# A change to a kernel

A Trainium2 kernel in Tile for eight cores. Each change is traced through the code before it is run; then its result is given, and at the end why.

## The inputs

From the reference program:

~~~python
kernel_name = 'mk_seq_preln_d1_jaxref_r4_aba6a8'
~~~

The reference program's inputs, by name, type and shape, before any split over the cores:

~~~text
L0_attn_x: bfloat16 [8, 1024, 256]
L0_attn_gamma: bfloat16 [256]
L0_attn_Wq: bfloat16 [256, 1024]
L0_attn_Wkv: bfloat16 [256, 2048]
L0_attn_W_bilinear: bfloat16 [16, 64, 64]
L0_attn_Wo: bfloat16 [1024, 256]
L0_ffn_ln1_g: bfloat16 [256]
L0_ffn_ln1_b: bfloat16 [256]
L0_ffn_w1: bfloat16 [1024, 256]
L0_ffn_b1: bfloat16 [1024]
L0_ffn_ln2_g: bfloat16 [1024]
L0_ffn_ln2_b: bfloat16 [1024]
L0_ffn_w2: bfloat16 [256, 1024]
L0_ffn_b2: bfloat16 [256]
~~~

## The kernel

This version passes the check below. Lines that stand in the diff are not repeated here, as marked.

~~~python
import numpy as np
import concourse.bass as bass
import concourse.tile as tile
from concourse import mybir
FP32 = mybir.dt.float32
FP16 = mybir.dt.float16
BF16 = mybir.dt.bfloat16
ACT = mybir.ActivationFunctionType
ALU = mybir.AluOpType
AX = mybir.AxisListType
N = 1024
DIM = 256
NT = 8
NP = 8
EPS = 1e-5
def input_shard_spec():
    return {"L0_attn_x": (("core_a", "core_b", "hbm"), None, None)}
def _tables():
    d = 64
    theta = (1.0 / np.float32(10000.0) ** (np.arange(0, d, 2, dtype=np.float32) / np.float32(d))).astype(np.float32)
    fr = np.arange(N, dtype=np.float32)[:, None] * theta[None, :]
    emb = np.concatenate([fr, fr], axis=-1).astype(np.float32)
    c, s = np.cos(emb).T, np.sin(emb).T
    idx = np.arange(64)
    sgn = np.where(idx % 2 == 0, -1.0, 1.0)[:, None]
# ... lines 26 to 32 stand in the diff
    nc = tc.nc
    I = {k[3:]: v[tuple(slice(None) for _ in v.shape)] for k, v in ins.items()}
    out = outs[0]
    tab_np, sgn_np = _tables()
    tab_d = nc.inline_tensor(tab_np, name="rope_tab")
    sgn_d = nc.inline_tensor(sgn_np, name="row_sign")
    eye_d = nc.inline_tensor(np.eye(128, dtype=np.float16), name="eye16")
    from contextlib import ExitStack
    with ExitStack() as st:
        cp = st.enter_context(tc.sbuf_pool(name="const", bufs=1))
        wp = st.enter_context(tc.sbuf_pool(name="work", bufs=2))
# ... lines 44 to 53 stand in the diff
        wkv = cp.tile([128, 2, 2048], BF16, name="wkv")
        nc.sync.dma_start(out=wkv[:], in_=I["attn_Wkv"].rearrange("(c p) n -> p c n", p=128))
        nc.scalar.dma_start(out=wq[:], in_=I["attn_Wq"].rearrange("(c p) n -> p c n", p=128))
        ident = cp.tile([128, 128], FP16, name="ident")
        nc.gpsimd.dma_start(out=ident[:], in_=eye_d[:, :])
        vecs = cp.tile([128, 6, 2], BF16, name="vecs")
        nc.gpsimd.dma_start(out=vecs[:, 0, :], in_=I["attn_gamma"].rearrange("(c p) -> p c", p=128), allow_slow_non_contiguous=True)
        tab = cp.tile([128, 3, 1024], FP16, name="tab")
        nc.gpsimd.dma_start(out=tab[:], in_=tab_d[:, :, :])
        sgn = cp.tile([128, 1], FP32, name="sgn")
        nc.gpsimd.dma_start(out=sgn[:], in_=sgn_d[:, :])
        bd = cp.tile([128, NP, 128], BF16, name="bd")
        bdp = cp.tile([128, NP, 128], BF16, name="bdp")
        nc.gpsimd.memset(bd[:], 0.0)
        nc.gpsimd.memset(bdp[:], 0.0)
        W = I["attn_W_bilinear"]
        for par in range(2):
            o = 64 * par
            wv_ = W[par::2].rearrange("q d e -> d q e")
            nc.sync.dma_start(out=bd[o:o + 64, :, o:o + 64], in_=wv_)
            nc.sync.dma_start(out=bdp[o:o + 64:2, :, o:o + 64], in_=wv_[1::2])
            nc.sync.dma_start(out=bdp[o + 1:o + 64:2, :, o:o + 64], in_=wv_[0::2])
        wo = cp.tile([128, 8, DIM], BF16, name="wo")
        nc.sync.dma_start(out=wo[:], in_=I["attn_Wo"].rearrange("(c p) n -> p c n", p=128))
        nc.gpsimd.dma_start(out=vecs[:, 1, :], in_=I["ffn_ln1_g"].rearrange("(c p) -> p c", p=128), allow_slow_non_contiguous=True)
        nc.gpsimd.dma_start(out=vecs[:, 2, :], in_=I["ffn_ln1_b"].rearrange("(c p) -> p c", p=128), allow_slow_non_contiguous=True)
        hv = cp.tile([128, 3, 8], BF16, name="hv")
        nc.gpsimd.dma_start(out=hv[:, 0, :], in_=I["ffn_b1"].rearrange("(c p) -> p c", p=128), allow_slow_non_contiguous=True)
        nc.gpsimd.dma_start(out=hv[:, 1, :], in_=I["ffn_ln2_g"].rearrange("(c p) -> p c", p=128), allow_slow_non_contiguous=True)
# ... lines 83 to 149 stand in the diff
                    for c in range(2):
                        nc.tensor.matmul(ps[:, i, :], xnT[:, c, t * 128:(t + 1) * 128],
# ... lines 152 to 335 stand in the diff
~~~

## The check

Each version is built for the chip and then run in the instruction-level simulator with its race detector on. The run must end, and the outputs must be finite and agree with the reference within bounds. A version can fail by a data race, a semaphore race, a deadlock, NaN or inf, wrong values, a read of memory that it has not written, or a refusal by the build. The simulator fills memory that was never written with NaN and refuses most reads of bytes that still belong to an earlier tile. Tile gives a tile its slot at its first write; tiles of one tag take their slots in the order in which the code first writes them, while other ready work may be reordered; a deadlock over slots is found when the kernel is built.

## Change 1, to the kernel above

~~~diff
--- before.py
+++ after.py
@@ -26,7 +26,8 @@
     cos2 = np.concatenate([c, c], 0)
     sin_signed = np.concatenate([s * sgn] * 2, 0)
     sin_partner = np.concatenate([s[idx ^ 1]] * 2, 0)
-    tab = np.stack([cos2, sin_signed, sin_partner], 1).astype(np.float16)
+    perm = (np.arange(128)[None, :] * 8 + np.arange(8)[:, None]).reshape(-1)
+    tab = np.stack([cos2, sin_signed, sin_partner], 1)[:, :, perm].astype(np.float16)
     col = np.where(np.arange(128) % 2 == 0, 1.0, -1.0).astype(np.float32)[:, None]
     return tab, col
 def kernel(tc, ins, outs):
@@ -44,10 +45,11 @@
         dp = st.enter_context(tc.tile_pool(name="dram", bufs=1, space=bass.MemoryType.DRAM))
         psS = st.enter_context(tc.psum_pool(name="psS", bufs=3))
         psM = st.enter_context(tc.psum_pool(name="psM", bufs=2))
+        held = [0]
         def mtile(shape, dt=FP32):
             return psM.tile(shape, dt, name="m", tag="m")
         x_sb = cp.tile([128, NT, DIM], BF16, name="x_sb")
-        xv = I["attn_x"][0].rearrange("(t p) d -> p t d", p=128)
+        xv = I["attn_x"][0].rearrange("(p t) d -> p t d", p=128)
         nc.sync.dma_start(out=x_sb[:, 0:4], in_=xv[:, 0:4])
         nc.scalar.dma_start(out=x_sb[:, 4:8], in_=xv[:, 4:8])
         wq = cp.tile([128, 2, 1024], BF16, name="wq")
@@ -83,67 +85,80 @@
         nc.gpsimd.dma_start(out=hv[:, 2, :], in_=I["ffn_ln2_b"].rearrange("(c p) -> p c", p=128), allow_slow_non_contiguous=True)
         b2bc = cp.tile([128, DIM], BF16, name="b2bc")
         nc.gpsimd.dma_start(out=b2bc[:], in_=I["ffn_b2"].partition_broadcast(128))
-        vecf = cp.tile([128, 3, 2], FP32, name="vecf")
+        ET = mybir.EngineType
+        st.enter_context(tc.manual_schedule(engines={ET.PE, ET.DVE, ET.Activation, ET.Pool, ET.SP}))
         st6 = cp.tile([128, NT, 6], FP32, name="st6")
         mv = cp.tile([128, NT, 2], FP32, name="mv")
-        rr = cp.tile([128, NT, 3], FP32, name="rr")
+        rr = cp.tile([128, NT], FP32, name="rr")
         xnT = cp.tile([128, 2, N], FP16, name="xnT")
+        xh = cp.tile([128, NT, DIM], FP16, name="xh")
         gam = cp.tile([128, 2], FP32, name="gam")
-        nc.vector.tensor_copy(out=gam[:], in_=vecs[:, 0, :])
-        for t in range(NT):
-            nc.vector.bn_stats(out=st6[:, t, :], in_=x_sb[:, t, :])
-            nc.vector.bn_aggr(out=mv[:, t, :], in_=st6[:, t, :])
         mhalf = cp.tile([128, NT], FP32, name="mhalf")
         nc.gpsimd.memset(mhalf[:], -0.5)
-        def double_rstd(var, r, tmp, n):
-            nc.gpsimd.tensor_scalar(out=tmp, in0=var, scalar1=EPS, scalar2=None, op0=ALU.add)
-            nc.gpsimd.tensor_tensor(out=tmp, in0=tmp, in1=mhalf[:, 0:n], op=ALU.pow)
-            nc.gpsimd.tensor_tensor(out=r, in0=tmp, in1=tmp, op=ALU.mult)
-            nc.gpsimd.tensor_tensor(out=r, in0=r, in1=var, op=ALU.mult)
-            nc.gpsimd.tensor_scalar(out=r, in0=r, scalar1=EPS, scalar2=None, op0=ALU.add)
+        nc.gpsimd.tensor_copy(out=gam[:], in_=vecs[:, 0, :])
+        def double_rstd(r, var, n):
+            nc.gpsimd.tensor_scalar(out=r, in0=var, scalar1=1.0 + EPS, scalar2=EPS * EPS, op0=ALU.mult, op1=ALU.add)
             nc.gpsimd.tensor_tensor(out=r, in0=r, in1=mhalf[:, 0:n], op=ALU.pow)
-            nc.gpsimd.tensor_tensor(out=r, in0=r, in1=tmp, op=ALU.mult)
-        double_rstd(mv[:, :, 1], rr[:, :, 0], rr[:, :, 1], NT)
-        with tc.psum_pool(name="psT", bufs=1) if False else ExitStack():
-            xh = cp.tile([128, NT, DIM], FP16, name="xh")
-            for t in range(NT):
+        for h in range(2):
+            for t in range(4 * h, 4 * h + 4):
+                nc.vector.bn_stats(out=st6[:, t, :], in_=x_sb[:, t, :])
+                nc.vector.bn_aggr(out=mv[:, t, :], in_=st6[:, t, :])
+            double_rstd(rr[:, 4 * h:4 * h + 4], mv[:, 4 * h:4 * h + 4, 1], 4)
+        for h in range(2):
+            for t in range(4 * h, 4 * h + 4):
                 nc.vector.tensor_scalar(out=xh[:, t, :], in0=x_sb[:, t, :], scalar1=mv[:, t, 0:1],
-                                        scalar2=rr[:, t, 0:1], op0=ALU.subtract, op1=ALU.mult)
+                                        scalar2=rr[:, t:t + 1], op0=ALU.subtract, op1=ALU.mult)
             for c in range(2):
-                pt = mtile([128, N], FP16)
-                for t in range(NT):
-                    nc.tensor.transpose(out=pt[:, t * 128:(t + 1) * 128], in_=xh[:, t, c * 128:(c + 1) * 128], identity=ident[:])
+                pt = mtile([128, 512], FP16)
+                for i in range(4):
+                    t = 4 * h + i
+                    nc.tensor.transpose(out=pt[:, i * 128:(i + 1) * 128], in_=xh[:, t, c * 128:(c + 1) * 128], identity=ident[:])
                 if c == 0:
-                    nc.vector.tensor_scalar(out=xnT[:, c, :], in0=pt[:], scalar1=gam[:, c:c + 1], scalar2=None, op0=ALU.mult)
+                    nc.vector.tensor_scalar(out=xnT[:, c, h * 512:(h + 1) * 512], in0=pt[:], scalar1=gam[:, c:c + 1], scalar2=None, op0=ALU.mult)
                 else:
-                    nc.scalar.activation(out=xnT[:, c, :], in_=pt[:], func=ACT.Copy, scale=gam[:, c:c + 1])
-        for q in range(NP):
-            pass
-        nc.gpsimd.tensor_scalar(out=bdp[:], in0=bdp[:], scalar1=sgn[:, 0:1], scalar2=None, op0=ALU.mult)
+                    nc.scalar.activation(out=xnT[:, c, h * 512:(h + 1) * 512], in_=pt[:], func=ACT.Copy, scale=gam[:, c:c + 1])
         kt = cp.tile([128, NP, N], FP16, name="kt")
         va = cp.tile([128, NT, 16, 65], FP16, name="va")
-        nc.gpsimd.memset(va[:, :, :, 64:65], 1.0)
         qz = [cp.tile([128, 2, 512], FP16, name=f"qz{p}") for p in range(NP)]
-        for p in range(NP):
-            nc.gpsimd.memset(qz[p][64:128, 0, :], 0.0)
-            nc.gpsimd.memset(qz[p][0:64, 1, :], 0.0)
-        def proj_kv(p):
+        def pool_head():
+            nc.gpsimd.tensor_scalar(out=bdp[:], in0=bdp[:], scalar1=sgn[:, 0:1], scalar2=None, op0=ALU.mult)
+        def pool_head2():
+            nc.gpsimd.memset(va[:, :, :, 64:65], 1.0)
+            for p in range(NP):
+                nc.gpsimd.memset(qz[p][64:128, 0, :], 0.0)
+                nc.gpsimd.memset(qz[p][0:64, 1, :], 0.0)
+        def g_k(p):
             kraw = wp.tile([128, N], FP16, name="kraw")
             for j in range(2):
+                while held[0]:
+                    yield
                 ps = mtile([128, 512])
                 for c in range(2):
                     nc.tensor.matmul(ps[:], wkv[:, c, p * 128:(p + 1) * 128], xnT[:, c, j * 512:(j + 1) * 512], start=c == 0, stop=c == 1)
                 nc.scalar.copy(out=kraw[:, j * 512:(j + 1) * 512], in_=ps[:])
+                yield
             kc = wp.tile([128, N], FP16, name="kc")
             ks = wp.tile([128, N], FP16, name="ks")
-            nc.gpsimd.tensor_tensor(out=kc[:], in0=kraw[:], in1=tab[:, 0, :], op=ALU.mult)
-            nc.vector.tensor_tensor(out=ks[:], in0=kraw[:], in1=tab[:, 2, :], op=ALU.mult)
             for j in range(2):
+                s = slice(j * 512, (j + 1) * 512)
+                nc.gpsimd.tensor_tensor(out=kc[:, s], in0=kraw[:, s], in1=tab[:, 0, s], op=ALU.mult)
+                e = nc.vector if p == 0 else nc.gpsimd
+                e.tensor_tensor(out=ks[:, s], in0=kraw[:, s], in1=tab[:, 2, s], op=ALU.mult)
+            yield
+            yield
+            yield
+            for j in range(2):
+                while held[0]:
+                    yield
                 ps = mtile([128, 512])
                 nc.tensor.matmul(ps[:], bd[:, p, :], kc[:, j * 512:(j + 1) * 512], start=True, stop=False)
                 nc.tensor.matmul(ps[:], bdp[:, p, :], ks[:, j * 512:(j + 1) * 512], start=False, stop=True)
                 nc.scalar.mul(out=kt[:, p, j * 512:(j + 1) * 512], in_=ps[:], mul=0.125)
+                yield
+        def g_v(p):
             for tb in range(2):
+                while held[0]:
+                    yield
                 ps = mtile([128, 4, 128])
                 for i in range(4):
                     t = tb * 4 + i
@@ -152,184 +167,309 @@
                                          wkv[:, c, 1024 + p * 128:1024 + (p + 1) * 128], start=c == 0, stop=c == 1)
                 nc.scalar.copy(out=va[:, tb * 4:(tb + 1) * 4, 2 * p:2 * p + 2, 0:64],
                                in_=ps[:].rearrange("p i (h d) -> p i h d", h=2))
-        def proj_q(p, half):
+                yield
+        def g_q(p, half):
             o = half * 512
+            while held[0]:
+                yield
             ps = mtile([128, 512])
             for c in range(2):
                 nc.tensor.matmul(ps[:], wq[:, c, p * 128:(p + 1) * 128], xnT[:, c, o:o + 512], start=c == 0, stop=c == 1)
             qraw = wp.tile([128, 512], FP16, name="qraw")
             nc.scalar.copy(out=qraw[:], in_=ps[:])
+            yield
             qsw = wp.tile([128, 512], FP16, name="qsw")
             nc.sync.dma_start(out=qsw[0:128:2, :], in_=qraw[1:128:2, :])
             nc.sync.dma_start(out=qsw[1:128:2, :], in_=qraw[0:128:2, :])
             qa = wp.tile([128, 512], FP16, name="qa")
+            nc.gpsimd.tensor_tensor(out=qa[:], in0=qraw[:], in1=tab[:, 0, o:o + 512], op=ALU.mult)
+            yield
+            yield
             qb = wp.tile([128, 512], FP16, name="qb")
-            nc.gpsimd.tensor_tensor(out=qa[:], in0=qraw[:], in1=tab[:, 0, o:o + 512], op=ALU.mult)
             nc.gpsimd.tensor_tensor(out=qb[:], in0=qsw[:], in1=tab[:, 1, o:o + 512], op=ALU.mult)
+            yield
+            yield
             for par in range(2):
                 s = slice(64 * par, 64 * par + 64)
                 nc.vector.tensor_tensor(out=qz[p][s, par, :], in0=qa[s, :], in1=qb[s, :], op=ALU.add)
-        def unit(p, t, attn):
-            P = wp.tile([128, 2, N], FP16, name="P", bufs=3)
-            tl = t % 4
-            for par in range(2):
-                S = psS.tile([128, N], FP32, name="S", tag="S")
-                for j in range(2):
-                    nc.tensor.matmul(S[:, j * 512:(j + 1) * 512], qz[p][:, par, tl * 128:(tl + 1) * 128],
-                                     kt[:, p, j * 512:(j + 1) * 512], start=True, stop=True)
-                nm = wp.tile([128, 1], FP32, name="nm", bufs=6)
-                nc.vector.tensor_reduce(out=nm[:], in_=S[:], axis=AX.X, op=ALU.max, negate=True)
-                nc.scalar.activation(out=P[:, par, :], in_=S[:], func=ACT.Exp, bias=nm[:, 0:1])
-            PT = wp.tile([128, 16, 128], FP16, name="PT", bufs=3)
-            nc.sync.dma_start_transpose(out=PT[:], in_=P[:].rearrange("p a n -> p (a n)"))
-            O = mtile([128, 2, 65])
-            for par in range(2):
-                for c in range(8):
-                    nc.tensor.matmul(O[:, par, :], PT[:, par * 8 + c, :], va[:, c, 2 * p + par, :], start=c == 0, stop=c == 7)
-            rc = wp.tile([128, 2, 1], FP32, name="rc", bufs=4)
-            nc.vector.reciprocal(out=rc[:], in_=O[:, :, 64:65])
-            nc.vector.tensor_tensor(out=attn[:, p * 128:(p + 1) * 128].rearrange("p (h d) -> p h d", h=2),
-                                    in0=O[:, :, 0:64], in1=rc[:].to_broadcast([128, 2, 64]), op=ALU.mult)
+            yield
         w1q = cp.tile([128, 2, 1024], BF16, name="w1q")
-        gp = cp.tile([128, 8, 258], FP16, name="gp")
+        gp = cp.tile([128, 8, 256], FP16, name="gp")
         b1f = cp.tile([128, 8], FP32, name="b1f")
         g1s = cp.tile([128, 2, 2], FP32, name="g1s")
         dbc = cp.tile([128, DIM], FP32, name="dbc")
         sc = cp.tile([128, 8], FP32, name="sc")
         ones_bf = cp.tile([128, 1], BF16, name="ones_bf")
-        nc.gpsimd.memset(ones_bf[:], 1.0)
-        def ffn_prep():
-            with tc.sbuf_pool(name="prep", bufs=1) as pp:
-                w1t = wp.tile([128, 2, 1024], BF16, name="g", tag="g", bufs=1)
-                w2t = pp.tile([128, 8, DIM], BF16, name="w2t")
-                nc.sync.dma_start_transpose(out=w1t[:], in_=I["ffn_w1"])
-                nc.sync.dma_start_transpose(out=w2t[:], in_=I["ffn_w2"])
-                ab = pp.tile([128, 2], FP32, name="ab")
-                nc.vector.tensor_reduce(out=ab[:, 0:1], in_=w1t[:], axis=AX.XY, op=ALU.add, apply_absolute_value=True)
-                nc.vector.tensor_reduce(out=ab[:, 1:2], in_=w2t[:], axis=AX.XY, op=ALU.add, apply_absolute_value=True)
-                onesf = pp.tile([128, 128], FP32, name="onesf")
-                nc.gpsimd.memset(onesf[:], 1.0)
-                pm = mtile([128, 2])
-                nc.tensor.matmul(pm[:], onesf[:], ab[:], start=True, stop=True)
-                mn = pp.tile([128, 2], FP32, name="mn")
-                nc.vector.tensor_scalar(out=mn[:], in0=pm[:], scalar1=1.0 / (1024 * 256), scalar2=EPS, op0=ALU.mult, op1=ALU.max)
-                nc.vector.reciprocal(out=sc[:, 0:2], in_=mn[:])
-                nc.vector.reciprocal(out=sc[:, 2:4], in_=sc[:, 0:2])
-                neg = wp.tile([128, 8 * DIM], BF16, name="gq", tag="gq", bufs=1)
-                w2q = pp.tile([128, 8, DIM], BF16, name="w2q")
-                for src, dst, k in ((w1t[:].rearrange("p a b -> p (a b)"), w1q[:].rearrange("p a b -> p (a b)"), 0),
-                                    (w2t[:].rearrange("p a b -> p (a b)"), w2q[:].rearrange("p a b -> p (a b)"), 1)):
-                    nc.vector.tensor_scalar(out=neg[:], in0=src, scalar1=sc[:, k:k + 1], scalar2=-0.5, op0=ALU.mult, op1=ALU.is_lt)
-                    nc.vector.tensor_scalar(out=dst, in0=src, scalar1=sc[:, k:k + 1], scalar2=0.5, op0=ALU.mult, op1=ALU.is_gt)
-                    nc.vector.tensor_tensor(out=dst, in0=dst, in1=neg[:], op=ALU.subtract)
-                nc.gpsimd.tensor_copy(out=b1f[:], in_=hv[:, 0, :])
-                nc.gpsimd.tensor_scalar(out=g1s[:, 0, :], in0=vecs[:, 1, :], scalar1=sc[:, 2:3], scalar2=None, op0=ALU.mult)
-                nc.gpsimd.tensor_scalar(out=g1s[:, 1, :], in0=vecs[:, 2, :], scalar1=sc[:, 2:3], scalar2=None, op0=ALU.mult)
-                g2 = pp.tile([128, 8, DIM], FP16, name="g2m")
-                g2f = pp.tile([128, 8, 1], FP32, name="g2f")
-                nc.gpsimd.tensor_copy(out=g2f[:, :, 0], in_=hv[:, 1, :])
-                for c in range(8):
-                    nc.vector.tensor_scalar(out=g2[:, c, :], in0=w2q[:, c, :], scalar1=g2f[:, c, :], scalar2=None, op0=ALU.mult)
-                ones16 = pp.tile([128, 128], FP16, name="ones16")
-                nc.gpsimd.memset(ones16[:], 1.0 / 1024)
-                pc = mtile([128, DIM])
-                for c in range(8):
-                    nc.tensor.matmul(pc[:], ones16[:], g2[:, c, :], start=c == 0, stop=c == 7)
-                csum = pp.tile([128, DIM], FP32, name="csum")
-                nc.vector.tensor_copy(out=csum[:], in_=pc[:])
-                for c in range(8):
-                    nc.vector.tensor_tensor(out=gp[:, c, 0:DIM], in0=g2[:, c, :], in1=csum[:], op=ALU.subtract)
-                nc.gpsimd.memset(gp[:, :, DIM:DIM + 2], 1.0)
-                bb = pp.tile([128, 8, 128], BF16, name="bb")
-                nc.gpsimd.tensor_copy(out=bb[:], in_=hv[:, 2, :].unsqueeze(2).to_broadcast([128, 8, 128]))
-                pd = mtile([128, DIM])
-                for c in range(8):
-                    nc.tensor.matmul(pd[:], bb[:, c, :], w2q[:, c, :], start=c == 0, stop=c == 7)
-                nc.vector.scalar_tensor_tensor(out=dbc[:], in0=pd[:], scalar=sc[:, 3:4], in1=b2bc[:], op0=ALU.mult, op1=ALU.add)
+        ones16c = cp.tile([128, 1], FP16, name="ones16c")
+        onesf = cp.tile([128, 128], FP32, name="onesf")
+        ones16 = cp.tile([128, 128], FP16, name="ones16")
+        ab = cp.tile([128, 2], FP32, name="ab")
+        mn = cp.tile([128, 2], FP32, name="mn")
+        g2f = cp.tile([128, 8, 1], FP32, name="g2f")
+        wt = wp.tile([128, 2, 8, DIM], BF16, name="g", tag="g", bufs=1)
+        wz = wp.tile([128, 2, 8, DIM], BF16, name="gq", tag="gq", bufs=1)
+        w1t = wt[:, 0].rearrange("p a b -> p (a b)")
+        w2t = wt[:, 1].rearrange("p a b -> p (a b)")
+        neg = wz[:, 0].rearrange("p a b -> p (a b)")
+        nc.sync.dma_start_transpose(out=w1t.rearrange("p (a b) -> p a b", a=2), in_=I["ffn_w1"])
+        nc.sync.dma_start_transpose(out=wt[:, 1], in_=I["ffn_w2"])
+        def g_prep():
+            nc.gpsimd.memset(ones_bf[:], 1.0)
+            nc.gpsimd.memset(ones16c[:], 1.0)
+            nc.gpsimd.memset(onesf[:], 1.0)
+            nc.gpsimd.memset(ones16[:], 1.0 / 1024)
+            nc.gpsimd.tensor_copy(out=b1f[:], in_=hv[:, 0, :])
+            nc.gpsimd.tensor_copy(out=g2f[:, :, 0], in_=hv[:, 1, :])
+            bb = wp.tile([128, 8, 128], BF16, name="bb", tag="aT")
+            nc.gpsimd.tensor_copy(out=bb[:], in_=hv[:, 2, :].unsqueeze(2).to_broadcast([128, 8, 128]))
+            for k in range(2):
+                nc.vector.tensor_reduce(out=ab[:, k:k + 1], in_=wt[:, k], axis=AX.XY, op=ALU.add, apply_absolute_value=True)
+            yield
+            while held[0]:
+                yield
+            pm = mtile([128, 2])
+            held[0] = 1
+            nc.tensor.matmul(pm[:], onesf[:], ab[:], start=True, stop=True)
+            yield
+            nc.vector.tensor_scalar(out=mn[:], in0=pm[:], scalar1=1.0 / (1024 * 256), scalar2=EPS, op0=ALU.mult, op1=ALU.max)
+            held[0] = 0
+            nc.vector.reciprocal(out=sc[:, 0:2], in_=mn[:])
+            nc.vector.reciprocal(out=sc[:, 2:4], in_=sc[:, 0:2])
+            yield
+            nc.gpsimd.tensor_scalar(out=g1s[:, 0, :], in0=vecs[:, 1, :], scalar1=sc[:, 2:3], scalar2=None, op0=ALU.mult)
+            nc.gpsimd.tensor_scalar(out=g1s[:, 1, :], in0=vecs[:, 2, :], scalar1=sc[:, 2:3], scalar2=None, op0=ALU.mult)
+            for src, dst, k in ((w2t, wz[:, 1].rearrange("p a b -> p (a b)"), 1),
+                                (w1t, w1q[:].rearrange("p a b -> p (a b)"), 0)):
+                nc.vector.tensor_scalar(out=neg, in0=src, scalar1=sc[:, k:k + 1], scalar2=-0.5, op0=ALU.mult, op1=ALU.is_lt)
+                yield
+                nc.vector.tensor_scalar(out=dst, in0=src, scalar1=sc[:, k:k + 1], scalar2=0.5, op0=ALU.mult, op1=ALU.is_gt)
+                yield
+                nc.vector.tensor_tensor(out=dst, in0=dst, in1=neg, op=ALU.subtract)
+                yield
+            w2q = wz[:, 1]
+            g2 = xh
+            for c in range(8):
+                nc.vector.tensor_scalar(out=g2[:, c, :], in0=w2q[:, c, :], scalar1=g2f[:, c, :], scalar2=None, op0=ALU.mult)
+                if c % 4 == 3:
+                    yield
+            yield
+            while held[0]:
+                yield
+            pc = mtile([128, DIM])
+            held[0] = 1
+            for c in range(8):
+                nc.tensor.matmul(pc[:], ones16[:], g2[:, c, :], start=c == 0, stop=c == 7)
+            yield
+            csum = wp.tile([128, DIM], FP16, name="csum", tag="qraw")
+            nc.vector.tensor_copy(out=csum[:], in_=pc[:])
+            held[0] = 0
+            yield
+            for c in range(8):
+                nc.vector.tensor_tensor(out=gp[:, c, 0:DIM], in0=g2[:, c, :], in1=csum[:], op=ALU.subtract)
+                if c % 2 == 1:
+                    yield
+            while held[0]:
+                yield
+            pd = mtile([128, DIM])
+            held[0] = 1
+            for c in range(8):
+                nc.tensor.matmul(pd[:], bb[:, c, :], w2q[:, c, :], start=c == 0, stop=c == 7)
+            yield
+            nc.vector.scalar_tensor_tensor(out=dbc[:], in0=pd[:], scalar=sc[:, 3:4], in1=b2bc[:], op0=ALU.mult, op1=ALU.add)
+            held[0] = 0
+            yield
         every_d = dp.tile([8, 128, NT, DIM], BF16, name="every")
         obuf = cp.tile([128, NT, DIM], BF16, name="obuf")
         x1d = {}
-        hT = {}
-        def post_attn(t, attn, hslot, hTt):
-            aT = wp.tile([128, 8, 128], FP16, name="aT")
+        def g_post(t, attn, hslot, hTt):
+            aT = wp.tile([128, 8, 128], FP16, name="aT", tag="aT")
             nc.sync.dma_start_transpose(out=aT[:], in_=attn[:])
+            yield
+            yield
+            yield
+            yield
+            while held[0]:
+                yield
             py = mtile([128, DIM])
+            held[0] = 1
             for c in range(8):
                 nc.tensor.matmul(py[:], aT[:, c, :], wo[:, c, :], start=c == 0, stop=c == 7)
+            yield
             x1 = wp.tile([128, DIM], FP32, name="x1")
             nc.vector.tensor_tensor(out=x1[:], in0=py[:], in1=x_sb[:, t, :], op=ALU.add)
+            held[0] = 0
             s6 = wp.tile([128, 6], FP32, name="s6")
             m2 = wp.tile([128, 2], FP32, name="m2")
-            r2 = wp.tile([128, 2], FP32, name="r2")
+            r2 = wp.tile([128, 1], FP32, name="r2")
             nc.vector.bn_stats(out=s6[:], in_=x1[:])
             nc.vector.bn_aggr(out=m2[:], in_=s6[:])
-            double_rstd(m2[:, 1:2], r2[:, 0:1], r2[:, 1:2], 1)
+            double_rstd(r2[:], m2[:, 1:2], 1)
+            yield
             xd = wp.tile([128, DIM], FP32, name="xd", bufs=5)
             nc.gpsimd.tensor_tensor(out=xd[:], in0=x1[:], in1=dbc[:], op=ALU.add)
             x1d[t] = xd
+            yield
             xh1 = wp.tile([128, DIM], FP16, name="xh1")
-            nc.vector.tensor_scalar(out=xh1[:], in0=x1[:], scalar1=m2[:, 0:1], scalar2=r2[:, 0:1], op0=ALU.subtract, op1=ALU.mult)
+            nc.vector.tensor_scalar(out=xh1[:], in0=x1[:], scalar1=m2[:, 0:1], scalar2=r2[:], op0=ALU.subtract, op1=ALU.mult)
+            yield
+            while held[0]:
+                yield
             pt = mtile([128, 2, 128], FP16)
             for c in range(2):
                 nc.tensor.transpose(out=pt[:, c, :], in_=xh1[:, c * 128:(c + 1) * 128], identity=ident[:])
             for c in range(2):
-                nc.vector.tensor_scalar(out=hTt[:, c, hslot * 128:(hslot + 1) * 128], in0=pt[:, c, :], scalar1=g1s[:, 0, c:c + 1],
-                                        scalar2=g1s[:, 1, c:c + 1], op0=ALU.mult, op1=ALU.add)
-        def ffn(tiles, hTt):
+                nc.scalar.activation(out=hTt[:, c, hslot * 128:(hslot + 1) * 128], in_=pt[:, c, :], func=ACT.Identity,
+                                     scale=g1s[:, 0, c:c + 1], bias=g1s[:, 1, c:c + 1])
+            yield
+        def g_ffn(tiles, hTt):
             n = 128 * len(tiles)
             g = wp.tile([128, 8, 512], FP16, name="g", tag="g", bufs=1)
             gq = wp.tile([128, 8, 512], BF16, name="gq", tag="gq", bufs=1)
             for hc in range(8):
+                while held[0]:
+                    yield
                 ph = mtile([128, 512])
                 for c in range(2):
                     nc.tensor.matmul(ph[:, 0:n], w1q[:, c, hc * 128:(hc + 1) * 128], hTt[:, c, 0:n], start=c == 0, stop=c == 1)
                 nc.scalar.activation(out=g[:, hc, 0:n], in_=ph[:, 0:n], func=ACT.Gelu, bias=b1f[:, hc:hc + 1])
                 nc.gpsimd.tensor_tensor(out=gq[:, hc, 0:n], in0=g[:, hc, 0:n], in1=g[:, hc, 0:n], op=ALU.mult)
+            yield
+            yield
+            q = {}
             for i, t in enumerate(tiles):
                 s = slice(i * 128, (i + 1) * 128)
-                po = mtile([128, 258])
+                while held[0]:
+                    yield
+                pq = mtile([128, 2])
+                held[0] = 1
                 for hc in range(8):
-                    nc.tensor.matmul(po[:, 0:257], g[:, hc, s], gp[:, hc, 0:257], start=hc == 0, stop=hc == 7)
+                    nc.tensor.matmul(pq[:, 0:1], g[:, hc, s], ones16c[:], start=hc == 0, stop=hc == 7)
                 for hc in range(8):
-                    nc.tensor.matmul(po[:, 257:258], gq[:, hc, s], ones_bf[:], start=hc == 0, stop=hc == 7)
+                    nc.tensor.matmul(pq[:, 1:2], gq[:, hc, s], ones_bf[:], start=hc == 0, stop=hc == 7)
+                yield
                 q = wp.tile([128, 4], FP32, name="q4")
-                nc.vector.tensor_scalar(out=q[:, 0:2], in0=po[:, 256:258], scalar1=1.0 / 1024, scalar2=None, op0=ALU.mult)
+                nc.vector.tensor_scalar(out=q[:, 0:2], in0=pq[:], scalar1=1.0 / 1024, scalar2=None, op0=ALU.mult)
+                held[0] = 0
                 nc.gpsimd.tensor_tensor(out=q[:, 2:3], in0=q[:, 0:1], in1=q[:, 0:1], op=ALU.mult)
                 nc.gpsimd.tensor_tensor(out=q[:, 1:2], in0=q[:, 1:2], in1=q[:, 2:3], op=ALU.subtract)
                 nc.gpsimd.tensor_scalar(out=q[:, 1:2], in0=q[:, 1:2], scalar1=EPS, scalar2=None, op0=ALU.add)
                 nc.gpsimd.tensor_tensor(out=q[:, 1:2], in0=q[:, 1:2], in1=mhalf[:, 0:1], op=ALU.pow)
                 nc.gpsimd.tensor_tensor(out=q[:, 3:4], in0=q[:, 1:2], in1=sc[:, 3:4], op=ALU.mult)
-                nc.vector.scalar_tensor_tensor(out=obuf[:, t, :], in0=po[:, 0:DIM], scalar=q[:, 3:4], in1=x1d[t][:], op0=ALU.mult, op1=ALU.add)
-        attnA = [cp.tile([128, 1024], FP16, name=f"attnA{t}") for t in range(4)]
-        for p in range(NP):
-            proj_q(p, 0)
-            proj_kv(p)
-            for t in range(4):
-                unit(p, t, attnA[t])
-            if p == 2:
-                ffn_prep()
+                while held[0]:
+                    yield
+                po = mtile([128, 256])
+                held[0] = 1
+                for hc in range(8):
+                    nc.tensor.matmul(po[:], g[:, hc, s], gp[:, hc, :], start=hc == 0, stop=hc == 7)
+                yield
+                nc.vector.scalar_tensor_tensor(out=obuf[:, t, :], in0=po[:], scalar=q[:, 3:4], in1=x1d[t][:], op0=ALU.mult, op1=ALU.add)
+                held[0] = 0
+                yield
+        attn = {t: cp.tile([128, 1024], FP16, name=f"attn{t}") for t in range(6)}
+        attn[6], attn[7] = attn[0], attn[1]
         hA = cp.tile([128, 2, 512], FP16, name="hA")
         hB = cp.tile([128, 2, 512], FP16, name="hB")
+        units = [(p, t) for p in range(NP) for t in range(4)] + [(p, t) for t in range(4, 8) for p in range(NP)]
+        LAG = 3
+        starts = {}
+        def at(slot, gen):
+            starts.setdefault(slot, []).append(gen)
         for p in range(NP):
-            proj_q(p, 1)
-        for t in range(4, 8):
-            attnB = wp.tile([128, 1024], FP16, name="attnB")
-            for p in range(NP):
-                unit(p, t, attnB)
-            if t == 4:
-                for u in range(4):
-                    post_attn(u, attnA[u], u, hA)
-            if t == 5:
-                ffn([0, 1, 2, 3], hA)
-            post_attn(t, attnB, t - 4, hB)
-        ffn([4, 5, 6, 7], hB)
+            b = 8 * p
+            if p == 1:
+                at(0, g_k(1))
+                at(1, g_q(1, 0))
+            elif p > 1:
+                at(b - 13, g_k(p))
+                at(b - 10, g_q(p, 0))
+            at(b, g_v(p))
+            at(b + 12 if p < 7 else b + 2, g_q(p, 1)) if p < 7 else at(b - 2, g_q(p, 1))
+        at(3, g_prep())
+        for i in range(4):
+            at(2 * (28 + i + LAG) + 3, g_post(i, attn[i], i, hA))
+        at(86, g_ffn([0, 1, 2, 3], hA))
+        for i in range(4, 8):
+            at(2 * (8 * i + 7 + LAG) + 3, g_post(i, attn[i], i - 4, hB))
+        at(146, g_ffn([4, 5, 6, 7], hB))
+        Pt, Ss, Os = {}, {}, {}
+        def qk(s):
+            p, t = units[s // 2]
+            par, tl = s % 2, t % 4
+            S = psS.tile([128, N], FP32, name="S", tag="S")
+            Ss[s] = S
+            for j in range(2):
+                nc.tensor.matmul(S[:, j * 512:(j + 1) * 512], qz[p][:, par, tl * 128:(tl + 1) * 128],
+                                 kt[:, p, j * 512:(j + 1) * 512], start=True, stop=True)
+        def soft(s):
+            u, par = s // 2, s % 2
+            if par == 0:
+                Pt[u] = wp.tile([128, 2, N], FP16, name="P", tag="P", bufs=4)
+            P, S = Pt[u], Ss.pop(s)
+            nm = wp.tile([128, 1], FP32, name="nm", bufs=6)
+            nc.vector.tensor_reduce(out=nm[:], in_=S[:], axis=AX.X, op=ALU.max, negate=True)
+            nc.scalar.activation(out=P[:, par, :], in_=S[:], func=ACT.Exp, bias=nm[:, 0:1])
+            if par == 1:
+                PT = wp.tile([128, 16, 128], FP16, name="PT", tag="PT", bufs=4)
+                nc.sync.dma_start_transpose(out=PT[:], in_=P[:].rearrange("p a n -> p (a n)"))
+                Pt[u] = PT
+        def pv(s):
+            u, par = s // 2, s % 2
+            p, t = units[u]
+            if par == 0:
+                Os[u] = mtile([128, 2, 65])
+            PT, O = Pt[u], Os[u]
+            for c in range(8):
+                nc.tensor.matmul(O[:, par, :], PT[:, par * 8 + c, :], va[:, c, 2 * p + par, :], start=c == 0, stop=c == 7)
+            if par == 1:
+                Pt.pop(u)
+        def norm(u):
+            p, t = units[u]
+            O = Os.pop(u)
+            rc = wp.tile([128, 2, 1], FP32, name="rc", bufs=4)
+            nc.vector.reciprocal(out=rc[:], in_=O[:, :, 64:65])
+            nc.vector.tensor_tensor(out=attn[t][:, p * 128:(p + 1) * 128].rearrange("p (h d) -> p h d", h=2),
+                                    in0=O[:, :, 0:64], in1=rc[:].to_broadcast([128, 2, 64]), op=ALU.mult)
+        pool_head()
+        k0, q0 = g_k(0), g_q(0, 0)
+        next(k0)
+        next(q0)
+        next(k0)
+        next(q0)
+        next(k0)
+        next(q0)
+        pool_head2()
+        for g in (k0, q0):
+            for _ in g:
+                pass
+        qk(0)
+        qk(1)
+        active = []
+        for s in range(190):
+            if s + 2 < 128:
+                qk(s + 2)
+            if s < 128:
+                soft(s)
+            if s >= 2 * LAG + 2 and s % 2 == 0 and s // 2 - LAG - 1 < 64:
+                norm(s // 2 - LAG - 1)
+            active += starts.pop(s, [])
+            nxt = []
+            for g in active:
+                try:
+                    next(g)
+                    nxt.append(g)
+                except StopIteration:
+                    pass
+            active = nxt
+            if 0 <= s - 2 * LAG < 128:
+                pv(s - 2 * LAG)
+            if s > 140 and not active and not starts:
+                break
         groups = [list(range(8))]
-        snd = dp.tile([128, NT, DIM], BF16, name="snd")
         with tc.collective(replica_groups=groups, shared_outs=[every_d[:]], sems=1) as cc:
             (recv,) = cc.sems
             inc = cc.remote_dma_broadcast_einops(every_d[:].rearrange("r p t d -> r p (t d)"), obuf[:].rearrange("p t d -> p (t d)"), remote_sem=recv, repeat="R p f -> S R p f")
             cc.wait_inc(recv, inc, acquire=[every_d[:]])
-        ov = out.rearrange("b (t p) d -> b p t d", p=128)
+        ov = out.rearrange("b (p t) d -> b p t d", p=128)
         engs = [nc.sync, nc.scalar, nc.sync, nc.scalar, nc.sync, nc.scalar, nc.sync, nc.scalar]
         for r in range(8):
             engs[r].dma_start(out=ov[r], in_=every_d[r])
~~~

### Trace

1. The diff, hunk by hunk.
 - `_tables`: the columns of `tab` are permuted by `perm`.
 - Head: `held`, and `xv` becomes `(p t)`.
 - Main hunk: manual schedule over five engines, a new `double_rstd`, `xh`/`xnT` in halves, and projections as generators (`g_k`, `g_v`) over `kraw`, `kc`, `ks`, `kt`, `va` and PSUM tag "m".
 - Last hunk: `g_q` over `qz`, `g_prep`, `g_post` and `g_ffn` as generators; `units`, `starts`, `qk`, `soft`, `pv`, `norm`; the slot loop; the output view `(p t)`; `snd` dropped.

2. Token order. `xv` now gives partition p, tile t the row 8p+t. Column j = t*128+p of `xnT` is therefore token 8p+t. `perm` at index t*128+p is p*8+t, the same token. The output uses `(p t)` as well. The three agree.

3. `double_rstd`. The old code formed r1 = (v+e)^-0.5, then (v·r1²+e)^-0.5·r1. Its square is 1/((v·r1²+e)(v+e)) = 1/(v+e(v+e)) = 1/(v(1+e)+e²). The new scalars `1.0 + EPS` and `EPS * EPS` are exactly that. Operands are SBUF on GpSimd, which is legal.

4. PSUM. `S` is 4 KiB, two banks, times 3 = 6; tag "m" has 2 banks; 8 in all. In trip s, `qk(s + 2)` is written while S(s) and S(s+1) live: three slots. Is the fourth safe? `soft(s)` precedes `qk(s + 3)`, so it is. For "m": O(u) is written at s=2u+6 and read by `norm` at s=2u+8. Any tile kept over a yield sets `held[0] = 1`, and every other generator tests it. That makes at most O plus one other, two slots.

5. Other tags. PT(u) is written in trip 2u+1 and last read by `pv` in trip 2u+7, where PT(u+3) is the fourth live: `bufs=4` holds. `aT` has 2 buffers: posts start at 65, 67, 69, 71, and post 0 issues its `py` reads in trip 69 before post 2 takes its tile. `xd` has 5, with tile 0's read by `g_ffn` before the sixth write near trip 109. Space: large constants about 119.5 KB, work about 82 KB, roughly 202.5 KB against about 212,800 bytes; the margin exceeds 5 KiB.

6. Emission order is decisive: is each `kt[:, p]` written before the `qk` that reads it? `units[4]` is (1, 0), so stage 8 is the first to use p=1. `qk(s + 2)` with s=6 emits it, at the start of trip 6, before that trip's `next(g)` calls. Its reads are `kt[:, p, j * 512:(j + 1) * 512]` for p=1 and `qz[1][:, 0, 0:128]`.

7. Who writes `kt[:, 1]`? Only `g_k(1)`, registered by `at(0, g_k(1))`.
 - Trip 0: j=0 projection to `kraw`, yield. Trip 1: j=1, yield.
 - Trip 2: the `kc` and `ks` products, first of three yields. Trips 3 and 4: the other two.
 - Trip 5: would emit the j=0 `kt` write; trip 6: j=1.
 Even undelayed, the j=1 half is emitted in trip 6 after `qk(8)`.

8. Does `held` move this? `at(3, g_prep())`: trip 3 ends at its first yield; in trip 4 it finds `held[0]` 0, takes `pm` and sets `held[0] = 1`. `g_prep` comes after `g_k(1)` in `active`. In trip 5 `g_k(1)` meets `while held[0]: yield` and yields; `g_prep` then clears it. So j=0 of `kt[:, 1]` is emitted in trip 6 and j=1 in trip 7. `qk(8)` (trip 6) precedes both, and `qk(9)` (trip 7) precedes the j=1 write.

9. Does the prologue write it? The prologue runs only `g_k(0)` and `g_q(0, 0)`, so `kt[:, 0]` alone. `kt` comes from the `bufs=1` pool with its own bytes, and no memset covers it. `kt[:, 1, :]` is never written when `qk(8)` reads it. A dependency tracked from emission order cannot make a read wait for a write emitted after it; that later write waits for the read instead.

10. The other operand: `at(1, g_q(1, 0))`. Trip 1 projection, 2 `qa`, 3 idle, 4 `qb`, 5 idle, 6 the adds into `qz[1]`. The adds come in trip 6, again after `qk(8)`. `pool_head2` zeroed only `qz[1][64:128, 0, :]` and `qz[1][0:64, 1, :]`; rows 0:64 of parity 0 are unwritten. Both operands of `qk(8)` hold never-written bytes.

11. Is p=2 the same? `g_k(2)` starts at 3 and finishes near trips 9 to 11; its reader `qk(16)` is in trip 14. `g_q(2, 0)` starts at 6 and adds near 11. Those are in time, and later p follow the same spacing. Only p=1 has the tight slots.

12. The far end: `at(b - 2, g_q(7, 1))` starts at 54 and adds at trip 59. `qk(62)` and `qk(63)`, unit (7, 3), come in trips 60 and 61 and still need half 0 of `qz[7]`. They would read columns of half 1, so tile 3's heads 14 and 15 would use tile 7's queries. `held` is 0 there: by count `g_prep` ends before 54, and the first `g_post` starts at 65. This is a second fault, finite and later.

13. Tail: `g_post(7)` starts at 135 and writes `hB` near 143, before `g_ffn` at 146. `wt` and `wz` are last read in `g_prep`, before `g_ffn` takes tags "g" and "gq" at 86. No cycle of slots appears.

14. Forecast. The first fault met is certain on every schedule that keeps emission order: `qk(8)` multiplies `kt[:, 1]` and `qz[1]` before any write to the needed bytes. The simulator's fill there is NaN, so the symptom may be worded as NaN, but the event is a read of unwritten SBUF. The swapped queries of step 12 rank second.

Verdict before the run: it reads memory that it has not written, or goes out of bounds (chance of passing: 4 in 100).

### Result

The version read memory that it had not written, or went out of bounds.

~~~text
concourse.bass_interp.WorkerFailure: Worker process crashed during simulation: 1 (exit code 1), 2 (exit code 1), 3 (exit code 1), 4 (exit code 1), 5 (exit code 1), 6 (exit code 1), 7 (exit code 1), 8 (exit code 1)
Worker 1 raised RuntimeError: Attempt to read data for sbuf tensor qz1_209 (id: 28) accessed memory that's partially uninitialized
(The other workers' errors are in this exception's `raised`, and on stderr.)
~~~

## Trying a fix

Step 10 found it: `qz1_209` is `qz[1]`, whose rows 0:64 of parity 0 `qk(8)` reads in trip 6, before the adds. Steps 7 and 8 show `kt[:, 1]` equally late. Seven trips cannot fit, so the prologue must finish both generators. Step 12's early overwrite is mended too.

~~~diff
--- before.py
+++ after.py
@@ -377,12 +377,9 @@
         for p in range(NP):
             b = 8 * p
-            if p == 1:
-                at(0, g_k(1))
-                at(1, g_q(1, 0))
-            elif p > 1:
+            if p > 1:
                 at(b - 13, g_k(p))
                 at(b - 10, g_q(p, 0))
             at(b, g_v(p))
-            at(b + 12 if p < 7 else b + 2, g_q(p, 1)) if p < 7 else at(b - 2, g_q(p, 1))
+            at(b + 12 if p < 7 else b + 2, g_q(p, 1))
         at(3, g_prep())
         for i in range(4):
@@ -439,5 +436,5 @@
         next(q0)
         pool_head2()
-        for g in (k0, q0):
+        for g in (k0, q0, g_k(1), g_q(1, 0)):
             for _ in g:
                 pass
~~~

Both p=1 operands are complete before `qk(0)`. `g_q(7, 1)` now starts at 58 and adds in trip 63, after `qk(63)` in trip 61 and before `qk(78)` in trip 76. At most two `qa` tiles live together, and no tile is added. The main risk is an untried part that the first crash hid, such as `g_prep`, slot order or numerical bounds. Chance of passing: 80 in 100.

The patched version passed the check.

The run confirms that no read now comes before its first write and that values agree; the patched version was not run on a chip. The patch cures the fault, since `g_k(1)` and `g_q(1, 0)`, which write every byte of `kt[:, 1]` and `qz[1]` that `qk(8)` reads and that `pool_head2` does not zero, are run to their ends before `qk(0)`; `g_v(1)` and `g_q(1, 1)` still run in the slot loop. It gives up the interleaving of `g_k(1)` and `g_q(1, 0)` with the first trips of the slot loop. The move of `g_q(7, 1)` to slot 58 was not tested alone. That the prologue "must finish both generators" is too strong: the writes need only be emitted before `qk(8)` in trip 6, so by count it would do to step the two generators partway in the prologue.

## Why change 1 failed

The rule that decides comes from the code and the message: a dependency tracked from emission order cannot make a read emitted ahead of every write of its bytes wait for one of them. Before the change, `proj_q(p, 0)` and `proj_kv(p)` were emitted whole before any `unit(p, t, attnA[t])`.

The uninitialized-read error is the simulator's; nothing printed here shows a chip making that check. Without one, the matmul would take whatever bytes SBUF held as queries and keys, and the values would be wrong.

The trace in hindsight. The forecast was right, and step 10 decided it; steps 7 to 9 found the other operand late as well, which the message does not test. The result settles the doubt in step 14 over wording: it is reported as an uninitialized read, not as NaN. The run of change 1 stopped before step 12's second fault could show in the outputs. The patched version does not have it: `g_q(7, 1)` starts at 58, so its adds come in trip 63, after `qk(62)` and `qk(63)` in trips 60 and 61.

To carry over. When projections become generators stepped by slot under a manual schedule, count for each first consumer the trip that emits its last operand write, held yields included, and place it against the consumer within that trip. Check the first pairs after the prologue and any buffer that a later half overwrites.
